# A change to a kernel

A Trainium2 kernel in raw Bass. Each change is traced through the code before it is run; then its result is given, and at the end why.

## The inputs

From the reference program:

~~~python
kernel_name = 'mk_decoder_preln_d2_seqx_r4_00a3cb'
~~~

The reference program's inputs, by name, type and shape:

~~~text
x: float32 [4, 512, 256]
ctx_1024: float32 [4, 1024, 256]
L0_attn_Wq: float32 [256, 256]
L0_attn_bq: float32 [256]
L0_attn_Wk: float32 [256, 256]
L0_attn_bk: float32 [256]
L0_attn_Wv: float32 [256, 256]
L0_attn_bv: float32 [256]
L0_xattn_gamma_media: float32 [256]
L0_xattn_beta_media: float32 [256]
L0_xattn_gamma_lat: float32 [256]
L0_xattn_beta_lat: float32 [256]
L0_xattn_Wq: float32 [256, 1024]
L0_xattn_bq: float32 [1024]
L0_xattn_Wkv: float32 [256, 2048]
L0_xattn_bkv: float32 [2048]
L0_xattn_Wo: float32 [1024, 256]
L0_xattn_bo: float32 [256]
L0_ffn_w1: float32 [1024, 256]
L0_ffn_conv_w: float32 [1024, 1, 3]
L0_ffn_conv_b: float32 [1024]
L0_ffn_w2: float32 [256, 1024]
L1_attn_Wq: float32 [256, 256]
L1_attn_bq: float32 [256]
L1_attn_Wk: float32 [256, 256]
L1_attn_bk: float32 [256]
L1_attn_Wv: float32 [256, 256]
L1_attn_bv: float32 [256]
L1_attn_Wo: float32 [256, 256]
L1_attn_bo: float32 [256]
L1_xattn_Wq: float32 [256, 256]
L1_xattn_bq: float32 [256]
L1_xattn_Wk: float32 [256, 256]
L1_xattn_bk: float32 [256]
L1_xattn_Wv: float32 [256, 256]
L1_xattn_bv: float32 [256]
L1_xattn_Wo: float32 [256, 256]
L1_xattn_bo: float32 [256]
L1_ffn_Wg: float32 [256, 8]
L1_ffn_bg: float32 [8]
L1_ffn_W1: float32 [8, 256, 256]
L1_ffn_b1: float32 [8, 256]
L1_ffn_W2: float32 [8, 256, 256]
L1_ffn_b2: float32 [8, 256]
~~~

## The kernel

This version passes the check below. Parts that the changes do not touch are left out, as marked.

~~~python
import concourse.bass as bass
import numpy as np
from concourse import mybir
from contextlib import ExitStack
F32 = mybir.dt.float32
F16 = mybir.dt.float16
BF16 = mybir.dt.bfloat16
ALU = mybir.AluOpType
ACT = mybir.ActivationFunctionType
AX = mybir.AxisListType
B, S, D = 4, 512, 256
NCTX = 1024
P = 128
NT = S // P
# ... lines 15 to 19 left out
NKV = NCTX + S
KT_TILES = NKV // P
LH, LD = 16, 16
HC = 3
GROUPS = 4
# ... lines 25 to 52 left out
ROW, _n = {}, 0
for _name, _w in [("abv", D), ("xbo", D), ("sbo", D), ("cbo", D), ("bg", NE), ("order", NE)]:
    ROW[_name] = _n
    _n += _w
NROW = _n
class Signal:
    def __init__(self, nc, ctx, name, per_batch=0, credit=0):
        self.sem = ctx.enter_context(nc.semaphore(name))
        self.per_batch, self.credit = per_batch, credit
    def at(self, b, n):
        return b * self.per_batch + n + self.credit
class Order:
    def __init__(self, eng, sem):
        self.eng, self.sem, self.n = eng, sem, 0
    def mark(self, ins):
        self.n += 1
        ins.then_inc(self.sem, 1)
    def wait(self, lag=0):
        self.eng.wait_ge(self.sem, self.n - lag)
    def link(self, ins):
# ... lines 73 to 79 stand in the diff
            return c_.enter_context(nc.sbuf_tensor(name, shape, dt))
        def sig(name, per_batch=0, credit=0):
            return Signal(nc, c_, name, per_batch, credit)
        wh, wl = sb("wh", [P, NW], F16), sb("wl", [P, NW], F16)
        tern = sb("tern", [P, 2, DC * HID], F16)
        x = sb("x", [P, NT, D])
        y = sb("y", [P, NT, D])
        y_pad = (sb("yT_hi", [P, DC, S + 2 * BL], F16), sb("yT_lo", [P, DC, S + 2 * BL], F16))
        yT = tuple(t[:, :, BL:BL + S] for t in y_pad)
        akT_pad = (sb("akT_hi", [P, DC, S + 2 * BL], F16), sb("akT_lo", [P, DC, S + 2 * BL], F16))
        col = sb("col", [P, NCOL])
        row = sb("row", [P, NROW])
        b2 = sb("b2", [NE, D])
        b2h, b2l = sb("b2h", [NE, D], F16), sb("b2l", [NE, D], F16)
        mask = sb("mask", [P, 4, 2 * P], BF16)
        rope_q = sb("rope_q", [P, 2, S])
        rope_k = sb("rope_k", [P, 2, NCTX])
        ident = sb("ident", [P, P])
        ident16 = sb("ident16", [P, P], F16)
        st = sb("st", [P, NT, 6])
# ... lines 100 to 102 left out
        c_st = sb("c_st", [P, NCTX // P, 6])
        c_mv = sb("c_mv", [P, NCTX // P, 2])
        c_ve = sb("c_ve", [P, NCTX // P])
        c_rstd = sb("c_rstd", [P, NCTX // P])
# ... lines 107 to 116 left out
        rl = sb("rl", [P, NT, LH // GROUPS])
        warm = sb("warm", [P, 4])
        sel = sb("sel", [P, 4, 4, P], F16)
        k_pad = sb("k_pad", [P, 1])
        sh_lo = sb("sh_lo", [P, 1])
        ARENA = 96 * 1024 + 512
        arena = sb("arena", [P, ARENA // 4])
        class Layout:
            def __init__(self, at=0):
                self.at = at
            def take(self, shape, dt=F32):
                n = int(np.prod(shape)) * (4 if dt == F32 else 2)
# ... lines 129 to 147 left out
        caff = Layout(69632).take([4, S])
        zT = Layout(77824).pair([DC, S])
        ctx_tok = Layout(81920).take([NCTX // P, D])
        lay = Layout(14336)
        aff = lay.take([2, S])
        aqT = lay.pair([DC, S])
        akT = tuple(t[:, :, BL:BL + S] for t in akT_pad)
# ... lines 155 to 164 left out
        qT = [lay.pair([S]) for _ in range(2)]
# ... lines 166 to 168 left out
        rt_o = lay.take([S])
        assert lay.at <= 57344
        lay = Layout(69632)
        oT = lay.pair([XH, S])
# ... lines 173 to 178 left out
        conv = lay.take([HB, S])
        g = lay.take([NM, S])
        gt = lay.take([2, HID])
        gi = lay.take([2, HID], F16)
        gq = lay.take([NM, S], F16)
        lay = Layout()
        crT = lay.pair([DC, NCTX])
        dq = lay.pair([DC, S])
        dk = lay.pair([DC, NCTX])
        kr = [lay.take([2, S]) for _ in range(2)]
        assert lay.at <= 28672
        lay = Layout(57344)
        kr += [lay.take([2, S]) for _ in range(2)]
        rt = lay.take([2, 2, S])
        lay = Layout(32768)
        qs = lay.take([LH // 2, S], F16)
        VW = LD + 1
        v17 = lay.take([NCTX // P, LH, VW])
        o32 = lay.take([2, S])
# ... lines 198 to 200 left out
        craw = arena[:, lay.at // 4:lay.at // 4 + DC * NCTX].rearrange("p (a b) -> p a b", a=DC)
        pr_ = lay.take([RING, S])
        ks = lay.take([LH // 2, NCTX], F16)
        assert lay.at == 98304
        sh = lay.take([2, P], F16)
        lay = Layout()
        ew = lay.take([2 * NE, 2, HE], F16)
        ewc = ew.rearrange("p a b c -> p (a b c)")
        raw = [arena[:, HE * (k + 1):HE * (k + 2)] for k in range(2 * NE - 1)] + [raw_last]
        hg = lay.take([2, DC, S])
        hgT = [lay.pair([DC, S]) for _ in range(2)]
        lg = lay.take([6, NT, NE])
        mT = lay.take([S], F16)
        assert lay.at <= 53760
        ps = c_.enter_context(nc.psum_tensor("ps", [P, 8, 512], F32))
        def banks(k, n):
            return ps[:, k:k + n, :].rearrange("p k n -> p (k n)")
        const_in, mask_in_s, mask_set, table_in, pads_set = (sig("const_in"), sig("mask_in"), sig("mask_set"), sig("table_in"),
                                                          sig("pads_set"))
        w_in = [sig(f"w_in{i}") for i in range(WCH)]
        w_hi, w_lo, b2_hi = sig("w_hi"), sig("w_lo"), sig("b2_hi")
        t_in, t_sum, t_all, t_done = sig("t_in"), sig("t_sum"), sig("t_all"), sig("t_done")
        y_in = sig("y_in", 16)
        x_in, craw_in, raw_in = sig("x_in", 16), sig("craw_in", 16), sig("raw_in", 32)
# ... lines 225 to 231 stand in the diff
        c_t, c_aff, c_hi, c_lo = sig("c_t", 4), sig("c_aff", 4), sig("c_hi", 4), sig("c_lo", 4)
        n_var, n_rs, n_ready = sig("n_var", 1), sig("n_rs", 1), sig("n_ready", NT)
        n_t, n_hi, n_lo = sig("n_t", DC), sig("n_hi", DC), sig("n_lo", DC)
        aff_done = sig("aff_done", 1)
        a_proj, a_q, a_hi, a_lo = sig("a_proj", 4), sig("a_q", 2), sig("a_hi", 4), sig("a_lo", 4)
        av_mm, av_hi, av_lo = sig("av_mm", 3), sig("av_hi", 3), sig("av_lo", 3)
        a_scores, a_max, a_exp = sig("a_scores", 2), sig("a_max", 2), sig("a_exp", 2)
        a_pt, a_pthi, a_ptlo, a_out = sig("a_pt", 2), sig("a_pthi", 2), sig("a_ptlo", 2), sig("a_out", 2)
        NU = 7 * XH
        NTI = NT * XH
        u_mm, u_hi, u_lo = sig("u_mm", NU), sig("u_hi", NU), sig("u_lo", NU, 1)
        s_mm, s_max, s_exp, s_rs = sig("s_mm", NTI), sig("s_max", NTI), sig("s_exp", NTI), sig("s_rs", NTI)
        s_hi, s_lo = sig("s_hi", NTI), sig("s_lo", NTI)
        th_in, tl_in = ([sig(f"{n_}{k}", 16 * NTI // 2) for k in range(2)] for n_ in ("th_in", "tl_in"))
        o_mm, o_q, o_hi, o_lo = sig("o_mm", NTI), sig("o_q", XH + 1), sig("o_hi", XH + 1), sig("o_lo", XH + 1)
        xo_mm, xo_added = sig("xo_mm", 2), sig("xo_added", 2)
        h_mm, h_mid, h_conv, h_silu = sig("h_mm", NM), sig("h_mid", NM), sig("h_conv", NM), sig("h_silu", NM)
        g_scale, g_scaled = sig("g_scale", NT), sig("g_scaled", NT)
        g_t, g_quant, gq_t, gq_done = sig("g_t", NT), sig("g_quant", NT), sig("gq_t", NT), sig("gq_done", NT)
        f_mm, f_added = sig("f_mm", NT), sig("f_added", NT)
        lq_mm, lq_hi, lq_lo = sig("lq_mm", 4), sig("lq_hi", 4), sig("lq_lo", 4)
# ... lines 253 to 255 left out
        kp_hi, kp_first_lo, kp_later_hi, kp_lo = sig("kp_hi", 2), sig("kp_first_lo", 1), sig("kp_later_hi", 2), sig("kp_lo", 3)
        rp_mm, rp_mul, rp_sum, rp_hi, rp_lo = sig("rp_mm", 2), sig("rp_mul", 2), sig("rp_sum", 2), sig("rp_hi", 2), sig("rp_lo", 2)
        lv_mm, lv_hi = sig("lv_mm", 6), sig("lv_hi", 6)
        ones_set = sig("ones_set", 1)
        sl_mm, sl_free, nm_done = sig("sl_mm", 2 * 112), sig("sl_free", 110), sig("nm_done", 2 * GROUPS)
        sh_in = sig("sh_in", 2 * GROUPS * 16)
        b_mm, b_exp, pv_mm = sig("b_mm", 192), sig("b_exp", 192), sig("pv_mm", 8 * 48)
        o_copied = sig("o_copied", 2 * GROUPS)
# ... lines 264 to 279 left out
        def rows4(v_, n=NT):
            return v_.unsqueeze(1).to_broadcast([P, n, v_.shape[-1]])
# ... lines 282 to 295 left out
        XS = float(np.float32(XD ** -0.5))
# ... lines 297 to 299 left out
        class Mode:
# ... lines 301 to 327 left out
            def part(self, a):
                g_, r = divmod(a, self.per_group)
                pp, r = divmod(r, NT * self.nch)
                i, ch = divmod(r, self.nch)
                return g_, pp, i, ch
        SELF_SELECT, SELF_VALUE = (2, 4, 6, 7, 8, 9, 10), (3, 5, 11, 12)
        CROSS_SELECT, CROSS_VALUE, CROSS_KEY = (3, 7, 11, 13, 14, 15, 16), (5, 6, 8, 9, 10, 12, 18, 19), (1, 2, 4)
        MODES = [Mode(0, 1, 0, 0, 0), Mode(1, 2, 39, 40, 64)]
        assert [m.n_slots for m in MODES] == [39, 71]
        block = c_.enter_context(nc.Block())
        @block.sync
        def _(sp):
            def load_context(t):
                sp.dma_start(ctx_tok, ctx_dram[bass.ds(t, 1)].rearrange("b (i p) d -> p (b i) d", p=P)).then_inc(c_in.sem, 16)
            sp.sem_inc(x_out.sem, 1)
            for k in range(2):
                sp.dma_start(tstage[k], tern_in[k]).then_inc(t_in.sem, 16)
            for k in range(WCH):
                if k == 2:
                    for dst, src in [(col, col_in), (row, row_in), (b2, b2_in), (ident, ident_in), (ident16, ident16_in)]:
                        sp.dma_start(dst[:], src).then_inc(const_in.sem, 16)
                if k == 4:
                    load_context(0)
                if k == 5:
                    sp.dma_start(mask_raw, mask_in).then_inc(mask_in_s.sem, 16)
                sp.dma_start(stage[:, k, :], w_dram[:, WC * k:WC * k + WC]).then_inc(w_in[k].sem, 16)
            for dst, src in [(rope_q, rope_q_in), (rope_k, rope_k_in)]:
                sp.dma_start(dst[:], src).then_inc(table_in.sem, 16)
            sp.wait_ge(w_lo.sem, WCH + 1)
            sp.wait_ge(t_done.sem, 2)
            def transpose_hi(b, n, s_, later):
                sp.wait_ge(s_hi.sem, s_hi.at(b, n + 1))
                if later:
                    sp.wait_ge(o_mm.sem, o_mm.at(b, n - 1))
                sp.dma_start_transpose(xpT[s_][0], xq[s_][0]).then_inc(th_in[s_].sem, 16)
            def transpose_lo(b, n, s_):
                sp.wait_ge(s_lo.sem, s_lo.at(b, n + 1))
                sp.dma_start_transpose(xpT[s_][1], xq[s_][1]).then_inc(tl_in[s_].sem, 16)
            for b in range(B):
                sp.wait_ge(x_out.sem, x_out.at(b, 0))
                sp.dma_start(x[:], x_dram[bass.ds(b, 1)].rearrange("b (i p) d -> p (b i) d", p=P)).then_inc(x_in.sem, 16)
                for n in range(2):
                    transpose_hi(b, n, n, False)
                    transpose_lo(b, n, n)
                for it in range(NTI // 2 - 1):
                    for s_ in range(2):
                        transpose_hi(b, 2 * it + 2 + s_, s_, True)
# ... lines 375 to 388 stand in the diff
                    if g_ == GROUPS - 1 and b < B - 1:
                        sp.wait_ge(b_mm.sem, b_mm.at(b, MODES[1].tile0 + MODES[1].tiles // 2))
                        load_context(b + 1)
                    shift_rows(MODES[1], g_)
                sp.wait_ge(e_added.sem, e_added.at(b, NE))
                sp.dma_start(out[bass.ds(b, 1)].rearrange("b (i p) d -> p (b i) d", p=P), x[:]).then_inc(x_out.sem, 16)
            sp.wait_ge(x_out.sem, x_out.at(B, 0))
        @block.gpsimd
        def _(pool):
            nc.gpsimd.memset(ones, 1.0).then_inc(pads_set.sem, 1)
            for t in (*y_pad, *akT_pad):
                nc.gpsimd.memset(t[:, :, 0:BL], 0.0).then_inc(pads_set.sem, 1)
                nc.gpsimd.memset(t[:, :, BL + S:], 0.0).then_inc(pads_set.sem, 1)
            nc.gpsimd.memset(sel[:], 0.0).then_inc(pads_set.sem, 1)
            pool.wait_ge(const_in.sem, 16 * 5)
            pool.wait_ge(mask_in_s.sem, 16)
            nc.gpsimd.tensor_copy(mask[:], mask_raw).then_inc(mask_set.sem, 1)
            def key_sum(b, j):
                if j < 2:
                    pool.wait_ge(kp_table.sem, kp_table.at(b, 2 * j + 2))
# ... lines 409 to 411 left out
            def key_lo(b, j):
                c, t0 = j // 2, 512 * (j % 2)
                nc.gpsimd.tensor_tensor(dk[1][:, c, t0:t0 + 512], kr[j][:, 0, :], dk[0][:, c, t0:t0 + 512], ALU.subtract)\
                  .then_inc(kp_lo.sem, 1)
            def later_keys(b, j):
# ... lines 417 to 422 left out
                nc.gpsimd.tensor_copy(dk[0][:, c, t0:t0 + 512], kr[j][:, 0, :]).then_inc(kp_later_hi.sem, 1)
# ... lines 424 to 463 left out
            for b in range(B):
                for k in range(5):
# ... lines 466 to 468 left out
                    for part in range(NORM_PARTS[k]):
                        at = slice(n * part, n * part + n)
                        pool.wait_ge(var_ready.sem, var_ready.at(b, NORM_AT[k] + part + 1))
# ... lines 472 to 490 left out
        def _(pe):
            mm = nc.tensor.matmul
            def product(out_, pairs):
                last, n = None, len(pairs)
                for k, ((lh, ll), (rh, rl_)) in enumerate(pairs):
# ... lines 496 to 499 left out
            def first_product(b, k, out_, pairs, y_left, hi_=y_hi, lo_=y_lo):
                for c, ((lh, ll), (rh, rl_)) in enumerate(pairs):
# ... lines 502 to 504 left out
                for c, ((lh, ll), (rh, rl_)) in enumerate(pairs):
# ... lines 506 to 582 left out
            def unit(b, h, par, k, free, bank=7):
# ... lines 584 to 588 left out
                elif k == 3:
                    last = product(ps[:, bank, :], [(W("xq", c, h * XD, XD), both(cT, slice(None), c, slice(NCTX, NKV)))
# ... lines 591 to 672 left out
            def latent(b):
                unit(b, 0, 0, FIRST[3], 2, FIRST_BANK[3])
                transpose_y(b, 0, LAT_AT)
                queries = [(W("xq", c, 0, XD), both(cT, slice(None), c, slice(NCTX, NKV))) for c in (1, 0)]
# ... lines 677 to 689 left out
            def bitnet(b):
# ... lines 691 to 700 left out
                for m in range(NM):
                    if m >= HB:
                        pe.wait_ge(h_conv.sem, h_conv.at(b, m - HB + 1))
                    for part in range(2):
                        for c in range(DC):
                            if m == 0:
                                half = (y_hi, y_lo)[part]
                                pe.wait_ge(half.sem, half.at(b, 2 * 1 + c + 1))
                            last = mm(ps[:, H_BANK[m % HB], :], tern[:, 0, HID * c + P * m:HID * c + P * m + P],
                                      yT[part][:, c, :], start=(c + part == 0), stop=(c + part == 2))
# ... lines 711 to 725 left out
                            pe.wait_ge(g_scaled.sem, g_scaled.at(b, 1))
                        if j >= 2:
                            pe.wait_ge(gq_done.sem, gq_done.at(b, j - 1))
                        dst = ps[:, GQ_BANK[j % 2], :].bitcast(F16)
                        for m in range(NM):
                            last = nc.tensor.transpose(dst[:, P * m:P * m + P], gi[:, j % 2, P * m:P * m + P], ident16[:])
                        last.then_inc(gq_t.sem, 1)
                    if j >= 1:
                        i = j - 1
                        pe.wait_ge(gq_done.sem, gq_done.at(b, i + 1))
                        if i == 0:
                            pe.wait_ge(g_scaled.sem, g_scaled.at(b, 2))
                        if i >= 2:
                            pe.wait_ge(f_added.sem, f_added.at(b, i - 1))
                        for m in range(NM):
                            last = mm(ps[:, F_BANK[i % 2], 0:D], gq[:, m, P * i:P * i + P], tern[:, 1, D * m:D * m + D],
                                      start=(m == 0), stop=(m == NM - 1))
                        last.then_inc(f_mm.sem, 1)
            def score_slot(b, mode, a):
# ... lines 745 to 753 stand in the diff
                    rows = slice(64 * e, 64 * e + 64)
                    mm(ps[:, 2 * (z % 2) + e, :], qs[rows, 2 * g_ + pp, P * i:P * i + P],
                       ks[rows, 2 * g_ + pp, 512 * ch:512 * ch + 512], start=True, stop=True).then_inc(sl_mm.sem, 1)
            def shift_slot(b, mode, g_):
                z = mode.z_shift[g_]
                last = mode.z_score[(g_ + 1) * mode.per_group - 1]
                pe.wait_ge(nm_done.sem, nm_done.at(b, GROUPS * mode.m + g_ + 1))
                pe.wait_ge(sl_free.sem, sl_free.at(b, mode.slot0 + max(z - 1, last + 1)))
                mm(ps[0:32, 2 * (z % 2), 0:P], nm32[:, g_ % 2].rearrange("p e r n -> p (e r n)"), ident[:],
                   start=True, stop=True).then_inc(sl_mm.sem, 2)
            def slots(b, mode, a0, a1):
                for a in range(a0, a1):
                    score_slot(b, mode, a)
                    if a and a % mode.per_group == 0:
                        shift_slot(b, mode, a // mode.per_group - 1)
            def turned_scores(b, mode, t, j):
# ... lines 770 to 776 stand in the diff
                    pe.wait_ge(sh_in.sem, sh_in.at(b, 16 * (GROUPS * mode.m + g_ + 1)))
                if n >= 3:
                    pe.wait_ge(b_exp.sem, b_exp.at(b, mode.tile0 + n - 2))
                rows = slice(64 * e, 64 * e + 64)
                mm(ps[:, 4 + n % 3, :], ks[rows, 2 * g_ + pp, P * kt:P * kt + P], qs[rows, 2 * g_ + pp, :],
                   start=True, stop=True).then_inc(b_mm.sem, 1)
            def weigh(b, mode, t, half):
                g_, kt = t // mode.nkt, t % mode.nkt
                if half == 0:
                    pe.wait_ge(b_exp.sem, b_exp.at(b, mode.tile0 + 4 * t + 4))
                    if t == 0:
                        pe.wait_ge(lv_hi.sem, lv_hi.at(b, (2, 6)[mode.m]))
                    if kt == 0 and g_:
                        pe.wait_ge(o_copied.sem, o_copied.at(b, GROUPS * mode.m + g_))
                cols = slice(S // 2 * half, S // 2 * half + S // 2)
                for j in range(4):
                    mm(ps[32 * j:32 * j + VW, 7, cols], v17[:, kt, 4 * g_ + j, :], pr_[:, (4 * t + j) % RING, cols],
                       start=(kt + half == 0), stop=(kt == mode.nkt - 1 and half == 1), skip_group_check=True)\
                        .then_inc(pv_mm.sem, 1)
            def output_slot(b, mode, g_):
                z = mode.z_output[g_]
                pe.wait_ge(sl_free.sem, sl_free.at(b, mode.slot0 + z - 1))
                pe.wait_ge(o_copied.sem, o_copied.at(b, GROUPS * mode.m + g_ + 1))
# ... lines 800 to 806 left out
            def first_self_products(b):
                sides = [W(name, c, 0, P) for name in ("sk", "sq") for c in range(DC)]
                for j in range(2):
                    for c in range(DC):
                        pe.wait_ge(y_hi.sem, y_hi.at(b, 2 * 2 + c + 1))
                        for part in range(2):
                            mm(ps[:, 4 + j, :], sides[2 * j + c][part], yT[0][:, c, :], start=(c + part == 0), stop=False)
# ... lines 814 to 818 left out
            def self_value(b, i):
                if i == 0:
                    pe.wait_ge(lq_lo.sem, lq_lo.at(b, 2 * DC))
                last = product(ps[:, 6 + i // 2, D * (i % 2):D * (i % 2) + D],
                               [(both(yT, slice(None), c, slice(P * i, P * i + P)), W("sv", c, 0, D)) for c in range(DC)])
                if i % 2:
                    last.then_inc(lv_mm.sem, 1)
            def cross_value(b, i):
# ... lines 827 to 829 left out
                    pe.wait_ge(lv_hi.sem, lv_hi.at(b, 2 + i // 2))
                last = product(ps[:, 7, D * (i % 2):D * (i % 2) + D],
                               [(both(crT, slice(None), c, slice(P * i, P * i + P)), W("cv", c, 0, D)) for c in range(DC)])
                if i % 2:
                    last.then_inc(lv_mm.sem, 1)
            def key_product(b, j, parts=(0, 1)):
                m, t0 = j // 2, 512 * (j % 2)
                for s_ in parts:
                    if j >= 2 and j + s_ > 2:
                        pe.wait_ge(kp_raw.sem, kp_raw.at(b, 2 * (j - 2) + s_))
                    last = product(ps[:, KEY_BANK[j][s_], :], [(W(("ck", "cks")[s_], c, P * m, P),
                                                                both(crT, slice(None), c, slice(t0, t0 + 512))) for c in range(DC)])
                    last.then_inc(kp_mm.sem, 1)
            def select(d_, src, kinds, p_, t0):
                c, jj = divmod(p_, 4)
                for part in range(2):
                    last = mm(d_, sel[:, kinds + part, jj, :], src[part][:, c, t0:t0 + 512], start=(part == 0), stop=(part == 1))
                return last
            def select_k(b, m_, p_):
                if p_ % 4 == 0:
# ... lines 850 to 856 stand in the diff
                    pe.wait_ge(rp_mul.sem, rp_mul.at(b, 2))
                bank = 0 if m_ and p_ == 0 else 4
                for ch in range(1 + m_):
                    last = select(ps[:, bank + ch, :], dk, 0, p_, 512 * ch)
                last.then_inc(sel_mm.sem, 1)
            def select_q(b, m_, p_):
                if p_ % 4 == 0:
                    split, n = ((lq_lo, 2 * (p_ // 4) + 2), (rp_lo, 1 + p_ // 4))[m_]
                    pe.wait_ge(split.sem, split.at(b, n))
                if p_:
                    pe.wait_ge(q_st.sem, q_st.at(b, LH // 2 * m_ + p_))
                elif m_:
                    pe.wait_ge(kp_table.sem, kp_table.at(b, 4))
                select(ps[:, 5 + m_, :], dq, 2, p_, 0).then_inc(sel_mm.sem, 1)
            def between_self(b, a):
# ... lines 872 to 878 stand in the diff
            def between_cross(b, a):
                if a in CROSS_KEY:
# ... lines 881 to 887 stand in the diff
            def attend(b, m_):
                mode = MODES[m_]
                for a in range(mode.upto(0)):
                    slots(b, mode, a, a + 1)
                    (between_self, between_cross)[m_](b, a)
                for t in range(mode.steps):
                    for half in range(2):
                        for j in range(2):
                            turned_scores(b, mode, t, 2 * half + j)
                        slots(b, mode, mode.upto(2 * t + half), mode.upto(2 * t + half + 1))
                        if 2 * t + half == mode.last_shift:
                            shift_slot(b, mode, GROUPS - 1)
                        if mode.output_after(2 * t + half) is not None:
                            output_slot(b, mode, mode.output_after(2 * t + half))
                        if t >= 2:
                            weigh(b, mode, t - 2, half)
                    if t == mode.steps - 2:
                        pe.wait_ge(sl_free.sem, sl_free.at(b, mode.slot0 + mode.n_slots))
                        transpose_chunk(0, 0)
                for t in range(mode.steps - 2, mode.steps):
                    for half in range(2):
                        weigh(b, mode, t, half)
                output_slot(b, mode, GROUPS - 1)
# ... lines 911 to 922 left out
            def self_attention(b):
# ... lines 924 to 929 left out
                select_k(b, 0, 0)
                select_q(b, 0, 0)
                attend(b, 0)
            def first_query(b):
                for s_, name in enumerate(("cq", "cqs")):
                    for c in range(DC):
                        pe.wait_ge(y_hi.sem, y_hi.at(b, 2 * 4 + c + 1))
                        for part in range(2):
                            mm(ps[:, 2 + s_, :], W(name, c, 0, P)[part], yT[0][:, c, :], start=(c + part == 0), stop=False)
                for s_, name in enumerate(("cq", "cqs")):
# ... lines 940 to 943 left out
            def second_query(b):
                pe.wait_ge(kp_table.sem, kp_table.at(b, 2))
                for s_, name in enumerate(("cq", "cqs")):
                    last = product(ps[:, 4 + s_, :], [(W(name, c, P, P), both(yT, slice(None), c)) for c in range(DC)])
                last.then_inc(rp_mm.sem, 1)
            def cross_attention(b):
# ... lines 950 to 955 left out
                select_k(b, 1, 0)
                select_q(b, 1, 0)
                attend(b, 1)
            def expert_hidden(b, e, par):
                for m in range(DC):
                    last = product(ps[:, 2 * par + m, :],
                                   [(tuple(ewc[:, bass.ds(2 * e * EW + HE * part + D * c + P * m, P)] for part in range(2)),
                                     both(zT, slice(None), c)) for c in range(DC)])
                    last.then_inc(e_h.sem, 1)
            def expert_out(b, e, par):
# ... lines 966 to 968 left out
                for i in range(NT):
                    last = product(ps[:, OUT_BANK[e] + i // 2, D * (i % 2):D * (i % 2) + D],
                                   [(both(hgT[par], slice(None), c, slice(P * i, P * i + P)),
                                     tuple(ewc[:, bass.ds(2 * e * EW + 2 * HE + HE * part + D * c, D)] for part in range(2)))
# ... lines 973 to 1030 left out
        def _(act):
# ... lines 1032 to 1179 left out
            def values_hi(b, n, t, bank):
                act.wait_ge(lv_mm.sem, lv_mm.at(b, n + 1))
                A(v17[:, 2 * t:2 * t + 2, :, 0:LD], ps[:, bank, :].rearrange("p (t h d) -> p t h d", t=2, d=LD), ACT.Copy)\
                    .then_inc(lv_hi.sem, 1)
            def attend(b, m_):
                mode = MODES[m_]
# ... lines 1186 to 1190 left out
                for n in range(mode.tiles):
                    g_, past = divmod(n - 4 * 2, 4 * mode.nkt)
                    if g_ >= 1 and past == 0:
                        copy_output(g_ - 1)
                    act.wait_ge(b_mm.sem, b_mm.at(b, mode.tile0 + n + 1))
                    if n >= RING:
                        act.wait_ge(pv_mm.sem, pv_mm.at(b, 8 * (mode.step0 + (n - RING) // 4 + 1)))
                    A(pr_[:, n % RING, :], ps[:, 4 + n % 3, :], ACT.Exp).then_inc(b_exp.sem, 1)
                split_hi(b, 3 + 2 * m_, yT, bias=("sbv", "cbv")[m_], only=(0,))
                copy_output(GROUPS - 1)
                split_hi(b, 3 + 2 * m_, yT, bias=("sbv", "cbv")[m_], only=(1,))
            def key_hi(b, j):
                act.wait_ge(kp_sum.sem, kp_sum.at(b, j + 1))
                A(dk[0][:, 0, 512 * j:512 * j + 512], kr[j][:, 0, :], ACT.Copy).then_inc(kp_hi.sem, 1)
            def key_raw(b, j, s_):
                act.wait_ge(kp_mm.sem, kp_mm.at(b, 2 * j + s_ + 1))
                A(kr[j][:, s_, :], ps[:, KEY_BANK[j][s_], :], ACT.Identity, bias=C(("cbk", "cbks")[s_], 1)).then_inc(kp_raw.sem, 1)
            def first_query_hi(b):
                act.wait_ge(rp_sum.sem, rp_sum.at(b, 1))
                A(dq[0][:, 0, :], rt[:, 0, 0, :], ACT.Copy).then_inc(rp_hi.sem, 1)
            def self_hi(b, j):
                act.wait_ge(lq_mm.sem, lq_mm.at(b, j + 1))
                c = j // 2
# ... lines 1214 to 1224 stand in the diff
                split_hi(b, 2, yT)
                self_hi(b, 0)
                self_hi(b, 1)
                stacked_k(b, 0, 0)
                self_hi(b, 2)
# ... lines 1230 to 1236 stand in the diff
                values_hi(b, 1, 1, 7)
                attend(b, 0)
            def cross_attention(b):
                key_hi(b, 0)
                split_hi(b, 4, yT)
                key_hi(b, 1)
                first_query_hi(b)
                key_raw(b, 2, 0)
                stacked_k(b, 1, 0)
                key_raw(b, 2, 1)
                key_raw(b, 3, 0)
# ... lines 1248 to 1254 stand in the diff
                values_hi(b, 5, 3, 7)
                attend(b, 1)
            def routed(b):
                if b < B - 1:
                    context_affine(b + 1)
                load_table(3, ACT.Gelu)
                split_hi(b, 6, zT)
                if b < B - 1:
                    context_hi(b + 1)
                for e in range(NE):
                    if e == 1:
                        act.wait_ge(r_oT.sem, r_oT.at(b, 1))
                        A(mT[0:NE, :], ps[0:NE, 5, :], ACT.Copy).then_inc(r_mT.sem, 1)
                    if e == 5 and b < B - 1:
                        next_hi(b + 1)
                    act.wait_ge(e_split.sem, e_split.at(b, 2 * (e // 2)))
                    for m in range(DC):
                        act.wait_ge(e_h.sem, e_h.at(b, 2 * e + m + 1))
                        A(hg[:, e % 2, m, :], ps[:, 2 * (e % 2) + m, :], ACT.Gelu, bias=C("b1", e * DC + m)).then_inc(e_gelu.sem, 1)
                if b < B - 1:
# ... lines 1275 to 1283 left out
        def _(dve):
# ... lines 1285 to 1546 left out
            def bitnet(b):
# ... lines 1548 to 1561 left out
                def before_tap(m):
                    dve.wait_ge(h_mid.sem, h_mid.at(b, m + 1))
                    dst = conv[:, m % HB, 1:S]
                    own.mark(STT(dst, ps[:, H_BANK[m % HB], 0:S - 1], taps[:, 3 * m:3 * m + 1], dst, ALU.mult, ALU.add))
                def after_tap(m):
                    dst = conv[:, m % HB, 0:S - 1]
                    STT(dst, ps[:, H_BANK[m % HB], 1:S], taps[:, 3 * m + 2:3 * m + 3], dst, ALU.mult, ALU.add).then_inc(h_conv.sem, 1)
# ... lines 1569 to 1574 left out
                def row_scales(i):
                    dve.wait_ge(g_t.sem, g_t.at(b, i + 1))
                    return scales(quant[:, 1, :, i:i + 1], banks(G_BANK[i], 2).unsqueeze(1), mw[:, 1:2], g_scale)
# ... lines 1578 to 1606 left out
            def max_slot(b, mode, a):
                z = mode.z_score[a]
                g_, pp, i, ch = mode.part(a)
                dve.wait_ge(sl_mm.sem, sl_mm.at(b, 2 * (mode.mm0 + z + 1)))
                V.tensor_reduce(nmx[:, g_ % 2, ch, :, pp, i], ps[:, 2 * (z % 2):2 * (z % 2) + 2, :], AX.X, ALU.max, negate=True)\
                    .then_inc(sl_free.sem, 1)
                if (a + 1) % mode.per_group == 0:
                    dve.wait_ge(sl_free.sem, sl_free.at(b, mode.slot0 + z + 1))
                    by_ch = [nmx[:, g_ % 2, k].rearrange("p e c i -> p e (c i)").unsqueeze(2).to_broadcast([P, 2, 2, 2 * NT])
# ... lines 1616 to 1621 left out
            def shift_split(b, mode, g_):
                z, n = mode.z_shift[g_], GROUPS * mode.m + g_
# ... lines 1624 to 1634 left out
            def outputs(b, mode, g_):
# ... lines 1636 to 1639 left out
                o = ps[:, 2 * (z % 2), :].rearrange("p (i j d) -> p i j d", i=NT, j=LH // GROUPS)
                own.link(V.reciprocal(rl[:], o[:, :, :, LD]))
                d0 = D // GROUPS * g_
                TT(y[:, :, d0:d0 + D // GROUPS].rearrange("p i (j d) -> p i j d", d=LD), o[:, :, :, 0:LD],
                   rl[:].unsqueeze(3).to_broadcast([P, NT, LH // GROUPS, LD]), ALU.mult)\
                    .then_inc((sl_free if g_ < GROUPS - 1 else y_ready).sem, 1)
# ... lines 1646 to 1649 left out
            def first_key_lo(b):
                dve.wait_ge(kp_hi.sem, kp_hi.at(b, 1))
                TT(dk[1][:, 0, 0:512], kr[0][:, 0, :], dk[0][:, 0, 0:512], ALU.subtract).then_inc(kp_first_lo.sem, 1)
            def rotate_query(b, m):
                dve.wait_ge(rp_mm.sem, rp_mm.at(b, m + 1))
                for s_, name in enumerate(("cbq", "cbqs")):
# ... lines 1656 to 1664 left out
            def attend(b, m_):
                mode = MODES[m_]
# ... lines 1667 to 1672 left out
                for t in range(mode.steps):
                    slots(b, mode, mode.upto(2 * t), mode.upto(2 * t + 1))
                    if 2 * t == mode.last_shift:
                        shift_split(b, mode, GROUPS - 1)
# ... lines 1677 to 1679 left out
                    if 2 * t + 1 == mode.last_shift:
                        shift_split(b, mode, GROUPS - 1)
# ... lines 1682 to 1684 left out
                add_rows(("sbo", "cbo")[m_])
                outputs(b, mode, GROUPS - 1)
                for c in range(DC):
                    split_lo(b, 3 + 2 * m_, yT, bias=("sbv", "cbv")[m_], only=(c,))
                    if m_ == 0:
                        key_table(b, 0, c)
                for i in range(NT + 1):
                    if i < NT:
                        dve.wait_ge(lx_mm.sem, lx_mm.at(b, NT * m_ + i + 1))
                        TT(x[:, i, :], ps[:, TILE_BANK[i], 0:D], x[:, i, :], ALU.add).then_inc(lx_added.sem, 1)
                    if i == NT - 1:
                        pair_moments(b, 0)
                    if i >= 1:
                        dve.wait_ge(lx_added.sem, lx_added.at(b, NT * m_ + i))
                        stats(x, i - 1)
                pair_moments(b, 1)
            def self_lo(b, j):
                dve.wait_ge(lq_hi.sem, lq_hi.at(b, j + 1))
                c = j // 2
# ... lines 1704 to 1710 stand in the diff
                split_lo(b, 2, yT)
                V.memset(v17[:, :, :, LD:VW], 1.0).then_inc(ones_set.sem, 1)
                self_lo(b, 0)
                self_lo(b, 1)
                first_q(b, 0)
                attend(b, 0)
            def cross_attention(b):
                normalise(b, 3, x, y)
                first_key_lo(b)
                split_lo(b, 4, yT)
                for s_ in range(2):
                    key_table(b, 1, s_)
                rotate_query(b, 0)
                first_query_sum(b)
                first_query_lo(b)
                first_q(b, 1)
                attend(b, 1)
            def split_hidden(b, e, par):
                dve.wait_ge(e_gelu.sem, e_gelu.at(b, 2 * e + 2))
# ... lines 1730 to 1738 left out
            def routed(b):
# ... lines 1740 to 1744 left out
                own.link(TT(lg[:, 2], lg[:, 0], lg[:, 1, :, 0:1].to_broadcast([P, NT, NE]), ALU.is_ge))
                own.link(TT(lg[:, 3], lg[:, 2], rows4(R("order", NE)), ALU.mult))
                own.link(V.tensor_reduce(lg[:, 1, :, 1], lg[:, 3], AX.X, ALU.max))
                own.link(TT(lg[:, 4], lg[:, 3], lg[:, 1, :, 1:2].to_broadcast([P, NT, NE]), ALU.is_equal))
# ... lines 1749 to 1786 left out
            own.mark(V.tensor_reduce(sh_lo[:], pad[:, 0, :, HC], AX.X, ALU.add))
            own.link(V.tensor_reduce(k_pad[:], pad[:, 1, :, HC], AX.X, ALU.add))
            own.link(TT(k_pad[:], k_pad[:], sh_lo[:], ALU.subtract))
            own.mark(TS_(k_pad[:], k_pad[:], 64.0, None, ALU.mult))
# ... lines 1791 to 1809 left out
    k, n = w.shape
    return w.reshape(k // P, P, n).transpose(1, 0, 2).reshape(P, -1)
def columns(v_):
    return v_.reshape(-1, P).T
def swap_halves(w):
    s = w.shape
    return w.reshape(s[:-1] + (LH, 2, LD // 2))[..., ::-1, :].reshape(s)
def window_mask():
    q, c = np.arange(P)[:, None], np.arange(2 * P)[None, :]
    near = (c // BL >= q // BL) & (c // BL <= q // BL + 2)
    m = np.zeros((P, 4, 2 * P), np.float32)
    for p_ in range(4):
        token = P * p_ - BL + c
        m[:, p_, :] = np.where(near & (token >= 0) & (token < S), 0.0, -1e30)
    return m
def rope_table(n, scale):
    inv = np.float32(1.0) / np.float32(10000.0) ** (np.arange(0, LD, 2, dtype=np.float32) / np.float32(LD))
    t = np.arange(n, dtype=np.float32)
    f = np.outer(np.float32(10.0) * (t / np.float32(n)), inv).astype(np.float32)
    cos, sin = np.cos(f).T, np.sin(f).T
# ... lines 1830 to 1835 stand in the diff
    i = {k: np.asarray(v_) for k, v_ in inputs.items()}
    names = dict(aq="L0_attn_Wq", ak="L0_attn_Wk", av="L0_attn_Wv", xq="L0_xattn_Wq", xkv="L0_xattn_Wkv",
                 xo="L0_xattn_Wo", g="L1_ffn_Wg")
    names_t = dict(sq="L1_attn_Wq", sk="L1_attn_Wk", sv="L1_attn_Wv", so="L1_attn_Wo", cq="L1_xattn_Wq",
                   ck="L1_xattn_Wk", cv="L1_xattn_Wv", co="L1_xattn_Wo")
    w = {k: i[n] for k, n in names.items()}
    w |= {k: i[n].T for k, n in names_t.items()}
    w["cqs"], w["cks"] = swap_halves(w["cq"]), swap_halves(w["ck"])
    weights = np.concatenate([chunks(w[k]) for k, _, _ in RESIDENT], 1)
    experts = np.concatenate([chunks(i[n][e]) for e in range(NE) for n in ("L1_ffn_W1", "L1_ffn_W2")], 1)
    ternary = np.stack([chunks(i["L0_ffn_w1"].T), chunks(i["L0_ffn_w2"].T)])
    bkv = i["L0_xattn_bkv"]
    cbq, cbk = i["L1_xattn_bq"], i["L1_xattn_bk"]
    cw = i["L0_ffn_conv_w"][:, 0, :].reshape(NM, P, 3).transpose(1, 0, 2).reshape(P, -1)
    cols = [columns(i["L0_attn_bq"]), columns(i["L0_attn_bk"]), columns(i["L0_xattn_bq"]), columns(bkv[:XIN]),
            columns(bkv[XIN:]), columns(i["L0_xattn_gamma_media"]), columns(i["L0_xattn_beta_media"]),
            columns(i["L0_xattn_gamma_lat"]), columns(i["L0_xattn_beta_lat"]), cw, columns(i["L0_ffn_conv_b"]),
            columns(i["L1_attn_bq"]), columns(i["L1_attn_bk"]), columns(i["L1_attn_bv"]), columns(cbq),
            columns(swap_halves(cbq)), columns(cbk), columns(swap_halves(cbk)), columns(i["L1_xattn_bv"]),
            columns(i["L1_ffn_b1"].reshape(-1)), np.full((P, 4), -0.5, np.float32), np.full((P, 1), ROUND, np.float32)]
    rows = np.concatenate([i["L0_attn_bv"], i["L0_xattn_bo"], i["L1_attn_bo"], i["L1_xattn_bo"], i["L1_ffn_bg"],
                           np.arange(NE, 0, -1, dtype=np.float32)])
    arrays = {
        "x": i["x"], "ctx": i["ctx_1024"], "ctx_t": i["ctx_1024"].transpose(0, 2, 1), "weights": weights,
# ... lines 1860 to 1866 stand in the diff
    aps = [nc.dram_tensor(k, v_.shape, mybir.dt.from_np(v_.dtype), kind="ExternalInput").ap() for k, v_ in arrays.items()]
    out = nc.dram_tensor("out", (B, S, D), F32, kind="ExternalOutput").ap()
    decoder(nc, *aps, out)
    r = run_bass_kernel_spmd(nc, [arrays], core_ids=[0])
    return r.results[0]["out"]
~~~

## The check

Each version is built for the chip and then run in the instruction-level simulator with its race detector on. The run must end, and the outputs must be finite and agree with the reference within bounds. A version can fail by a data race, a semaphore race, a deadlock, NaN or inf, wrong values, a read of memory that it has not written, or a refusal by the build. The simulator fills memory that was never written with NaN and refuses most reads of bytes that still belong to an earlier tile. The race detector takes semaphore waits and drains, with what follows from them, as order. Queue order serves between TensorE's matmuls and transposes, except in the row-tile case below; on another engine it does not order a compute instruction's write after an earlier compute instruction's read, whatever the distance. It also counts as data races, when nothing orders them, two engines on one PSUM bank and 32-partition quadrant, reads included; two matmuls from different row tiles of one tiling mode into one bank and quadrant; and two Pool instructions in which different Q7 cores both read or both write the same 16 partitions, the cores being counted from each operand's start partition. A wait on an engine's compute instruction covers its earlier compute instructions. Most reads of SBUF or PSUM bytes last written under another tensor's name are refused, padding included.

## Change 1, to the kernel above

~~~diff
--- before.py
+++ after.py
@@ -73,7 +73,7 @@
         self.mark(ins)
         self.wait()
 def decoder(nc, x_dram, ctx_dram, ctxT_dram, w_dram, moe_in, tern_in, col_in, row_in, b2_in, mask_in,
-            rope_q_in, rope_k_in, ident_in, ident16_in, out):
+            rope_q_in, rope_k_in, ident_in, ident16_in, k_pad_in, out):
     c_ = ExitStack()
     with c_:
         def sb(name, shape, dt=F32):
@@ -225,7 +225,9 @@
         ew_hi, ew_lo = sig("ew_hi", 2 * NE), sig("ew_lo", 2 * NE)
         x_out = sig("x_out", 16, 1)
         sel_set = sig("sel_set")
-        sel_mm, k_st, q_st = sig("sel_mm", 32), sig("k_st", LH), sig("q_st", LH)
+        sel_mm, k_st, q_st = sig("sel_mm", 20), sig("k_st", 4), sig("q_st", LH)
+        pad_in = sig("pad_in", 16)
+        ks_in = [None, None] + [sig(f"ks_in{p_}", 2 * 48) for p_ in range(2, 8)]
         var_ready, rstd_ready = sig("var_ready", 10), sig("rstd_ready", 10)
         y_ready, y_t, y_hi, y_lo = sig("y_ready", 22), sig("y_t", 14), sig("y_hi", 14), sig("y_lo", 14)
         c_in, c_var, c_rs, c_ready = sig("c_in", 16), sig("c_var", 1), sig("c_rs", 2), sig("c_ready", 2 * NT)
@@ -375,14 +377,38 @@
                         transpose_lo(b, 2 * it + 2 + s_, s_)
                 sp.wait_ge(xo_added.sem, xo_added.at(b, 2))
                 sp.dma_start(craw, ctxT_dram[bass.ds(b, 1)].rearrange("b (c p) t -> p (b c) t", p=P)).then_inc(craw_in.sem, 16)
+                sp.dma_start(ks[HC:P:4, 2:8, :], k_pad_in.unsqueeze(1).to_broadcast([P // 4, 6, NCTX])).then_inc(pad_in.sem, 16)
+                def stack_keys(m_, p_):
+                    c, jj = divmod(p_, 4)
+                    n = (S, NCTX)[m_]
+                    for copy, part in enumerate((0, 0, 1)):
+                        sp.dma_start(ks[copy:P:4, p_, 0:n], dk[part][32 * jj:32 * jj + 32, c, 0:n]).then_inc(ks_in[p_].sem, 16)
                 def shift_rows(mode, g_):
                     sp.wait_ge(sl_free.sem, sl_free.at(b, mode.slot0 + mode.z_shift[g_] + 1))
                     sp.dma_start(qs[HC:P:32, 2 * g_:2 * g_ + 2, :], sh[0:32, g_ % 2, :]).then_inc(sh_in.sem, 16)
-                for g_ in range(GROUPS):
+                sp.wait_ge(lq_lo.sem, lq_lo.at(b, 1))
+                for p_ in range(2, 4):
+                    stack_keys(0, p_)
+                sp.wait_ge(lq_lo.sem, lq_lo.at(b, 3))
+                for p_ in range(4, 6):
+                    stack_keys(0, p_)
+                shift_rows(MODES[0], 0)
+                for p_ in range(6, 8):
+                    stack_keys(0, p_)
+                for g_ in range(1, GROUPS):
                     shift_rows(MODES[0], g_)
+                sp.wait_ge(kp_first_lo.sem, kp_first_lo.at(b, 1))
+                sp.wait_ge(kp_lo.sem, kp_lo.at(b, 1))
+                for p_ in range(2, 4):
+                    stack_keys(1, p_)
                 shift_rows(MODES[1], 0)
-                for done, n in ((lv_mm, 6), (k_st, LH), (q_st, LH)):
+                sp.wait_ge(kp_lo.sem, kp_lo.at(b, 3))
+                for p_ in range(4, 8):
+                    stack_keys(1, p_)
+                for done, n in ((lv_mm, 6), (k_st, 4), (q_st, LH)):
                     sp.wait_ge(done.sem, done.at(b, n))
+                for p_ in range(2, 8):
+                    sp.wait_ge(ks_in[p_].sem, ks_in[p_].at(b, 96))
                 sp.dma_start(arena[:, HE:HE * 2 * NE], moe_in[:, 0:HE * (2 * NE - 1)]).then_inc(raw_in.sem, 16)
                 sp.dma_start(raw_last, moe_in[:, HE * (2 * NE - 1):HE * 2 * NE]).then_inc(raw_in.sem, 16)
                 for g_ in range(1, GROUPS):
@@ -745,9 +771,14 @@
                 z = mode.z_score[a]
                 g_, pp, i, ch = mode.part(a)
                 if i + ch == 0:
-                    n = LH // 2 * mode.m + 2 * g_ + pp + 1
-                    pe.wait_ge(k_st.sem, k_st.at(b, n))
-                    pe.wait_ge(q_st.sem, q_st.at(b, n))
+                    p_ = 2 * g_ + pp
+                    if p_ < 2:
+                        pe.wait_ge(k_st.sem, k_st.at(b, 2 * mode.m + p_ + 1))
+                    else:
+                        pe.wait_ge(ks_in[p_].sem, ks_in[p_].at(b, 48 * (mode.m + 1)))
+                        if p_ == 2 and mode.m == 0:
+                            pe.wait_ge(pad_in.sem, pad_in.at(b, 16))
+                    pe.wait_ge(q_st.sem, q_st.at(b, LH // 2 * mode.m + p_ + 1))
                 if z >= 2:
                     pe.wait_ge(sl_free.sem, sl_free.at(b, mode.slot0 + z - 1))
                 for e in range(2):
@@ -770,7 +801,9 @@
                 n, g_, kt = 4 * t + j, t // mode.nkt, t % mode.nkt
                 pp, e = divmod(j, 2)
                 if t + j == 0:
-                    pe.wait_ge(k_st.sem, k_st.at(b, LH // 2 * (mode.m + 1)))
+                    if mode.m == 1:
+                        pe.wait_ge(kp_lo.sem, kp_lo.at(b, 3))
+                    pe.wait_ge(k_st.sem, k_st.at(b, 2 * (mode.m + 1)))
                     pe.wait_ge(q_st.sem, q_st.at(b, LH // 2 * (mode.m + 1)))
                     pe.wait_ge(lv_hi.sem, lv_hi.at(b, (1, 5)[mode.m]))
                 if kt + j == 0:
@@ -850,7 +883,7 @@
                     split, n = ((lq_lo, 2 * (p_ // 4) + 1), (kp_lo, 1 + 2 * (p_ // 4)))[m_]
                     pe.wait_ge(split.sem, split.at(b, n))
                 if p_:
-                    pe.wait_ge(k_st.sem, k_st.at(b, LH // 2 * m_ + p_))
+                    pe.wait_ge(k_st.sem, k_st.at(b, 2 * m_ + p_))
                 elif m_:
                     pe.wait_ge(kp_first_lo.sem, kp_first_lo.at(b, 1))
                 if m_ and p_ == 1:
@@ -872,7 +905,8 @@
                 if a == 1:
                     self_product(b, 3)
                 elif a in SELF_SELECT:
-                    select_k(b, 0, SELF_SELECT.index(a) + 1)
+                    if a == SELF_SELECT[0]:
+                        select_k(b, 0, 1)
                     select_q(b, 0, SELF_SELECT.index(a) + 1)
                 elif a in SELF_VALUE:
                     self_value(b, SELF_VALUE.index(a))
@@ -881,7 +915,8 @@
                     n = CROSS_KEY.index(a) + 1
                     key_product(b, 2 + n // 2, (n % 2,))
                 elif a in CROSS_SELECT:
-                    select_k(b, 1, CROSS_SELECT.index(a) + 1)
+                    if a == CROSS_SELECT[0]:
+                        select_k(b, 1, 1)
                     select_q(b, 1, CROSS_SELECT.index(a) + 1)
                 elif a in CROSS_VALUE:
                     cross_value(b, CROSS_VALUE.index(a))
@@ -1214,11 +1249,11 @@
                 A((dk[0][:, c, 0:S], dq[0][:, c, :])[j % 2], ps[:, 4 + j, :], ACT.Identity, bias=C(("sbk", "sbq")[j % 2], c))\
                     .then_inc(lq_hi.sem, 1)
             def stacked_k(b, m_, p_):
-                act.wait_ge(sel_mm.sem, sel_mm.at(b, LH * m_ + 2 * p_ + 1))
+                act.wait_ge(sel_mm.sem, sel_mm.at(b, 10 * m_ + 2 * p_ + 1))
                 n = (S, NCTX)[m_]
                 A(ks[:, p_, 0:n], banks(0 if m_ and p_ == 0 else 4, 1 + m_), ACT.Identity, bias=k_pad[:]).then_inc(k_st.sem, 1)
             def stacked_q(b, m_, p_):
-                act.wait_ge(sel_mm.sem, sel_mm.at(b, LH * m_ + 2 * p_ + 2))
+                act.wait_ge(sel_mm.sem, sel_mm.at(b, 10 * m_ + (2 * p_ + 2 if p_ < 2 else p_ + 3)))
                 A(qs[:, p_, :], ps[:, 5 + m_, :], ACT.Copy, scale=(LD ** -0.5, 1.0)[m_]).then_inc(q_st.sem, 1)
             def self_attention(b):
                 load_table(2, ACT.Exp)
@@ -1230,7 +1265,8 @@
                 self_hi(b, 3)
                 act.wait_ge(ones_set.sem, ones_set.at(b, 1))
                 for p_ in range(1, 8):
-                    stacked_k(b, 0, p_)
+                    if p_ == 1:
+                        stacked_k(b, 0, 1)
                     stacked_q(b, 0, p_)
                     if p_ == 2:
                         values_hi(b, 0, 0, 6)
@@ -1248,7 +1284,8 @@
                 for p_ in range(1, 8):
                     if 2 <= p_ <= 4:
                         values_hi(b, p_, p_ - 2, 7)
-                    stacked_k(b, 1, p_)
+                    if p_ == 1:
+                        stacked_k(b, 1, 1)
                     stacked_q(b, 1, p_)
                     if p_ == 1:
                         key_raw(b, 3, 1)
@@ -1704,7 +1741,7 @@
                 hi, lo = (t[:, c, 0:S] for t in (dk, dq)[j % 2])
                 STT(lo, ps[:, 4 + j, :], C(("sbk", "sbq")[j % 2], c), hi, ALU.add, ALU.subtract).then_inc(lq_lo.sem, 1)
             def first_q(b, m_):
-                dve.wait_ge(sel_mm.sem, sel_mm.at(b, LH * m_ + 2))
+                dve.wait_ge(sel_mm.sem, sel_mm.at(b, 10 * m_ + 2))
                 TS_(qs[:, 0, :], ps[:, 5 + m_, :], (LD ** -0.5, 1.0)[m_], None, ALU.mult).then_inc(q_st.sem, 1)
             def self_attention(b):
                 normalise(b, 2, x, y)
@@ -1830,6 +1867,10 @@
     c = np.tile(np.concatenate([cos, cos]), (P // LD, 1))
     s = np.tile(np.concatenate([-sin, sin]), (P // LD, 1))
     return (np.stack([c, s], 1) * scale).astype(np.float32)
+def key_pads():
+    pads = np.zeros((P // 4, NCTX), np.float16)
+    pads[0::16], pads[8::16] = -64.0, 64.0
+    return pads
 def kernel(**inputs):
     import concourse.bacc as bacc
     from concourse.bass_utils import run_bass_kernel_spmd
@@ -1860,7 +1901,7 @@
         "experts": experts, "ternary": ternary, "cols": np.concatenate(cols, 1),
         "rows": np.broadcast_to(rows, (P, NROW)), "b2": i["L1_ffn_b2"], "window": window_mask(),
         "rope_q": rope_table(S, LD ** -0.5), "rope_k": rope_table(NCTX, 1.0),
-        "eye": np.eye(P, dtype=np.float32), "eye16": np.eye(P, dtype=np.float16),
+        "eye": np.eye(P, dtype=np.float32), "eye16": np.eye(P, dtype=np.float16), "k_pad": key_pads(),
     }
     arrays = {f"in_{k}": np.ascontiguousarray(v_) for k, v_ in arrays.items()}
     nc = bacc.Bacc("TRN2", target_bir_lowering=False, num_devices=1)
~~~

### Trace

1. The hunks, in order.
 - `decoder` takes `k_pad_in`.
 - `sel_mm` goes 32→20 per batch and `k_st` LH→4. `pad_in` (16) and `ks_in[2..7]` (96 each) are new.
 - SP: one pad DMA into `ks[3::4, 2:8, :]`; `stack_keys` DMAs from `dk` into `ks` for p_ 2–7, for both modes; new waits before the expert load.
 - PE `score_slot`: waits `k_st` for p_ 0,1, else `ks_in` and `pad_in`.
 - PE `turned_scores`: waits `k_st` 2 or 4, plus `kp_lo` 3 in mode 1.
 - PE `select_k`, `between_self` and `between_cross`: only p_ 0 and 1 are selected for K.
 - ACT `stacked_k`/`stacked_q` and DVE `first_q`: new `sel_mm` counts.
 - Host: `key_pads()` and the `"k_pad"` array, last in the dict.

2. Arguments. The dict ends eye, eye16, k_pad; the parameters end `ident_in, ident16_in, k_pad_in, out`. The order matches. The DRAM name is `in_k_pad`, distinct from the SBUF name `k_pad`.

3. `sel_mm` counts. Self PE order is k0=1, q0=2, k1=3, q1=4, q2=5 … q7=10. `stacked_k` waits 2p+1: 1, 3. `stacked_q` waits 4 for p=1, then p+3: 5 … 10. `first_q` waits 2. Cross adds 10, total 20. `k_st` runs 1, 2 (self), 3, 4 (cross); `select_k(b,1,1)` waits 2+1=3. All agree.

4. Where do the DMA'd rows land? Destination row 4r+copy takes source 32·jj+r. With e = r//16 this is row 64e+4d+copy, matching `rows = slice(64 * e, 64 * e + 64)` and head pair p_. Copies are hi, hi, lo. The lines that set `sel` are left out, so the hi/lo order against Q cannot be checked. The stride of four on `HC:P:4` and `pad[:, :, :, HC]`-style indexing fit row 4r+c.

5. Pad values: `pads[0::16]=-64` gives rows 3, 67; `pads[8::16]=64` gives rows 35, 99. `qs[HC:P:32]` fills exactly 3, 35, 67, 99. `k_pad` is 64·(pad[1]−pad[0]), so opposite signs are expected, and r=0 negative is the natural reading. How `pad` is filled is left out. Source and destination are both fp16, so the HWDGE DMA does no cast; both shapes are [32, 6, 1024].

6. Is the `ks` region free when the pad DMA goes out? `ks` is 8·1024·2 = 16384 bytes ending at 98304, so 81920–98304. `ctx_tok` is 81920–90112; its contents were consumed before layer-0 cross attention. Layer-0 buffers at 69632 and up feed `xo_mm`, and SP waits `xo_added` 2, so those are finished. BitNet still follows: conv, g, gt, gi, gq. `banks(G_BANK[i], 2)` suggests HID=1024, hence g 16384 + gt 8192 + gi 4096 + gq 8192 = 36864 plus conv. `craw`, 8192 bytes at the start of `pr_` and so below `ks`, is already loaded at this moment and must not meet BitNet. With `craw` from 57344, as the layout suggests, above it only 98816−65536 = 33280 bytes remain, too few for 36864. So BitNet lies below `craw`, clear of `ks`; its base line is left out.

7. Do self DMAs read ready keys? `self_lo` j=0 is dk c=0 and j=2 is dk c=1. SP waits `lq_lo` 1 before p_ 2,3 (c=0) and 3 before p_ 4–7 (c=1). DVE waits `lq_hi` first, so the hi part is covered. Cross: `kp_first_lo` covers j=0, `kp_lo` 1 covers j=1 (c=0, columns 512–1023), and 3 covers j=2,3. p_ 2,3 need c=0 only. Every source byte is written.

8. Can cross keys overwrite `dk` while a self DMA still reads it? PE waits `ks_in[7]` at 48 in the group-3 scores, before the group-3 `b_mm`. ACT waits all self `b_mm` before `key_hi(b, 0)`; `first_key_lo` waits `kp_hi`, and the later writers depend on cross ACT work. Closed by `act.wait_ge(b_mm.sem, ...)`.

9. Can cross stacking overwrite `ks` while self PE reads it? SP waits `kp_first_lo`, which needs `kp_hi`, which follows ACT's last self `b_mm`. Scores precede that on PE. The write-after-write against the self DMAs follows the same chain. Pads occupy other rows.

10. Turned scores: t=0 waits only `k_st` 2. Does p_ 2–7 lack a wait there? Each group's first tile waits `sh_in`, which needs that group's shift slot, which PE issued after scores that had waited `ks_in[p_]`. The pads come from `pad_in` at p_=2, mode 0, ahead of all such reads. In mode 1 the added `kp_lo` 3 replaces what `k_st` 16 used to imply for the key work before `pr_` is filled.

11. PSUM. Self tiles write banks 4,5,6: bank 4 is covered by `k_st` 2, bank 5 by `q_st` 8, bank 6 by `lv_hi` 1. Cross: `select_k(1,1)` uses 4,5, covered by `k_st` 4; Q uses 6, covered by `q_st` 16. Removing K selections removes writers, ACT's reads of them and the waits in `select_k`.

12. Shared semaphore: three DMAs add to one `ks_in[p_]`. The Trainium skill's DMA page warns that intermediate values do not say which bytes landed. Waits are at 48 and 96, the full totals, and mode 1 starts only after 48 was met, so no other increment can stand in.

13. Deadlock by SP order. Self: `lq_lo` 3, then p_ 4,5, then shift 0, then p_ 6,7. Shift 0 is issued at a=8; p_ 4 scores start at a=16, p_ 6 at a=24. `select_q` p=4 at a=7 already needs `lq_lo` 4. Cross: p_ 2 is needed at a=16, and `slots` runs `score_slot` before `shift_slot` there; SP stacks p_ 2,3 before shift 0. p_ 4 is needed at a=32, while `kp_lo` 3 depends on key products at a=1, 2, 4. ACT in cross takes values_hi 2,3,4 before q2,q3,q4; PE supplies values by a=6, 9, 12 against q at 7, 11, 13. No cycle.

14. The expert load overwrites `dk`: SP waits `ks_in[2..7]` at 96, so the DMA reads are done; `k_st` 4 covers the PE key selections. `load_context(b+1)` hits `ks` p_ 0–3 only after half the cross tiles, groups 0 and 1, and their scores came earlier.

15. Forecast: no fault on the printed lines. The riskiest new access is the DMA read of `dk` beside its rewrite, closed by the `ks_in` to `b_mm` to `kp_hi` chain and by the 96 waits. The remaining doubt is the unseen `sel` order and pad signs, which would give wrong values.

Verdict before the run: it passes the check (chance of passing: 83 in 100).

### Result

The version passed the check.

## Why change 1 passed

A near version failed with a data race:

~~~text
RaceCondition: Single-core race (core 0)
WRITE(arena) without proper synchronization with prior op READ(arena) which is Pool instruction #43, but this WRITE is only synchronized with Pool instructions through #38.
Prior Instruction I-1079 :  PL TensorTensor wait:S[kp_later_hi]>=1 out=[dt.float16@arena_set+9216:[[49408, 128], [1, 512]]] in=[dt.float32@arena_set+14336:[[24704, 128], [1, 512]], dt.float16@arena_set+7168:[[49408, 128], [1, 512]]] op=AluOpType.subtract  update:S[kp_lo]++1
[cut]
~~~

From that version to this one:

~~~diff
--- before.py
+++ after.py
@@ -802,4 +802,6 @@
                 pp, e = divmod(j, 2)
                 if t + j == 0:
+                    if mode.m == 1:
+                        pe.wait_ge(kp_lo.sem, kp_lo.at(b, 3))
                     pe.wait_ge(k_st.sem, k_st.at(b, 2 * (mode.m + 1)))
                     pe.wait_ge(q_st.sem, q_st.at(b, LH // 2 * (mode.m + 1)))
~~~

The place most easily broken was the Pool work on later keys. The old first turned tile of mode 1 waited for `k_st` 16. That implied `select_k` with p_ = 4, which waited for `kp_lo` 1+2·1 = 3. With only p_ 0 and 1 left, `select_k` waits for `kp_lo` 1. `sh_in` adds no more, because SP issues `shift_rows(MODES[1], 0)` before its own wait for `kp_lo` 3.

The near version lacks `pe.wait_ge(kp_lo.sem, kp_lo.at(b, 3))`. Its message names a Pool subtract reading fp32 at element 14336, byte 57344. That is `kr[2]`, first taken at `Layout(57344)`. Its fp16 operands, 7168 and 9216, are `dk` hi and lo at c=1, so this is `key_lo` for j=2. The writer is not named. Likely it is `A(pr_[:, n % RING, :], ..., ACT.Exp)`, if `pr_` starts there; the lines fixing that base are left out. ACT waits for `b_mm`, so PE's wait passes on to the write.

The rule, from the check and the message, is that a write needs a wait that covers the earlier read on another engine. A chip run of either version: not run.

The trace in hindsight. The forecast was right. Step 10 decided it: "the added `kp_lo` 3 replaces what `k_st` 16 used to imply for the key work before `pr_` is filled". It stated this without tracing the `select_k` path or the `kr[2]` bytes, and step 15 ranked the `dk` rewrite as riskier.



Steps 4, 5 and 6 rested partly on left-out lines: how `sel` and `pad` are filled, and where BitNet and `craw` lie. The pass settles, for the simulator, the hi/lo order and the overlap of the early pad DMA with BitNet. It does not by itself settle the pad signs: the pads are the same for every key, so a wrong sign adds one constant per query, which cancels in `outputs` unless `ACT.Exp` leaves its range.

To carry over. When a change moves work off a counted semaphore, list what the old full count implied for other engines' reads of memory that is reused next, and find the wait that now covers each read.
